# A change to a kernel

A Trainium2 kernel in Tile for eight cores. Each change is traced through the code before it is run; then its result is given, and at the end why.

## The inputs

From the reference program:

~~~python
kernel_name = 'mk_adaln_ffn_d1_seqx_r2_428bd9'
~~~

The reference program's inputs, by name, type and shape, before any split over the cores:

~~~text
x: bfloat16 [32, 128, 2048]
cond_128: bfloat16 [32, 128]
L0_cond_W0: bfloat16 [128, 128]
L0_cond_b0: bfloat16 [128]
L0_cond_W1: bfloat16 [128, 128]
L0_cond_b1: bfloat16 [128]
L0_cond_W2: bfloat16 [128, 8]
L0_cond_b2: bfloat16 [8]
L0_cond_weight: bfloat16 [8, 128, 128, 1]
L0_cond_bias_k: bfloat16 [8, 128]
L0_ffn_W_base: bfloat16 [2048, 2048]
L0_ffn_b_base: bfloat16 [2048]
L0_ffn_W_router: bfloat16 [8, 2048]
L0_ffn_b_router: bfloat16 [8]
L0_ffn_lora_A: bfloat16 [8, 2048, 16]
L0_ffn_lora_B: bfloat16 [8, 16, 2048]
~~~

## The kernel

This version passes the check below.

~~~python
import concourse.bass as bass
import concourse.tile as tile
from concourse import mybir
from concourse.libnrt import PhysicalAddress, logical_to_physical_core_id, get_dma_mask_from_physical
BF = mybir.dt.bfloat16
F32 = mybir.dt.float32
ALU = mybir.AluOpType
ACT = mybir.ActivationFunctionType
AX = mybir.AxisListType
ET = mybir.EngineType
RANKS = [list(range(8))]
S8 = ("core_a", "core_b", "hbm")
def input_shard_spec():
    return {
        "x": (S8, None, None),
        "cond_128": (S8, None),
        "L0_ffn_W_base": (None, S8),
        "L0_ffn_W_router": (None, S8),
        "L0_ffn_lora_A": (None, S8, None),
    }
def kernel(tc, ins, outs):
    nc = tc.nc
    out = outs[0]
    x = ins["x"]
    W = ins["L0_ffn_W_base"]
    NB, P, D = 4, 128, 2048
    NK = 16
    NL = 136
    DEP = mybir.DependencyInfo(mybir.DependencyClass.Sync, mybir.DependencyReason.DATA)
    from contextlib import ExitStack
    es = ExitStack()
    cst = es.enter_context(tc.sbuf_pool(name="cst", bufs=1))
    big = es.enter_context(tc.sbuf_pool(name="big", bufs=1))
    wrk = es.enter_context(tc.sbuf_pool(name="wrk", bufs=2))
    wrk1 = es.enter_context(tc.sbuf_pool(name="wrk1", bufs=1))
    pacc = es.enter_context(tc.psum_pool(name="pacc", bufs=4))
    py = es.enter_context(tc.psum_pool(name="py", bufs=2))
    pl = es.enter_context(tc.psum_pool(name="pl", bufs=1))
    ms = ExitStack()
    ms.enter_context(tc.manual_schedule())
    ident = cst.tile([P, P], BF, name="ident")
    nc.gpsimd.memset(ident[:], 0.0)
    nc.gpsimd.affine_select(out=ident[:], in_=ident[:], compare_op=ALU.not_equal, fill=1.0, base=0, pattern=[[-1, P]], channel_multiplier=1)
    condT = cst.tile([P, NB], BF, name="condT")
    w0 = cst.tile([P, P], BF, name="w0")
    b0 = cst.tile([P, 1], BF, name="b0")
    w1 = cst.tile([P, P], BF, name="w1")
    b1 = cst.tile([P, 1], BF, name="b1")
    w2 = cst.tile([P, 8], BF, name="w2")
    b2 = cst.tile([P, 8], BF, name="b2")
    bks = cst.tile([P, P], BF, name="bks")
    br = cst.tile([P, 8], BF, name="br")
    wk = cst.tile([P, 8, P], BF, name="wk")
    wr = cst.tile([8, 256], BF, name="wr")
    lb = cst.tile([P, D], BF, name="lb")
    bb = cst.tile([P, D], BF, name="bb")
    wn_all = big.tile([P, 16, 256], BF, name="wn_all")
    wn = [wn_all[:, a0:a0 + n, :] for a0, n in ((0, 2), (2, 2), (4, 4), (8, 4), (12, 4))]
    xb = [big.tile([P, D], BF, name=f"x{b}") for b in range(NB)]
    WID = (256, 256 + NL, 512, 512, 512)
    OFF = (0, 256, 512, 1024, 1536)
    send_all = big.tile([P, 2 * sum(WID)], BF, name="send_all")
    send = [send_all[:, 2 * sum(WID[:i]):2 * sum(WID[:i + 1])].rearrange("p (k c) -> p k c", k=2) for i in range(5)]
    WT = [big.tile([P, NK, w], BF, name=f"WT{i}") for i, w in enumerate(WID)]
    def load_wn(i):
        n = 128 * (2, 2, 4, 4, 4)[i]
        return nc.sync.dma_start(out=wn[i], in_=W[OFF[i]:OFF[i] + n, :].rearrange("(a p) d -> p a d", p=P))
    nc.gpsimd.dma_start(out=b1[:], in_=ins["L0_cond_b1"][:].rearrange("(p o) -> p o", o=1))
    nc.gpsimd.dma_start(out=w2[:], in_=ins["L0_cond_W2"][:, :])
    nc.gpsimd.dma_start(out=b2[:], in_=ins["L0_cond_b2"][:].rearrange("(o k) -> o k", o=1).to_broadcast([P, 8]))
    nc.sync.dma_start(out=condT[:], in_=ins["cond_128"][:, :].rearrange("b e -> e b"), allow_slow_non_contiguous=True)
    nc.scalar.dma_start(out=w0[:], in_=ins["L0_cond_W0"][:, :])
    nc.sync.dma_start(out=b0[:], in_=ins["L0_cond_b0"][:].rearrange("(p o) -> p o", o=1))
    nc.scalar.dma_start(out=w1[:], in_=ins["L0_cond_W1"][:, :])
    load_wn(0)
    nc.sync.dma_start(out=wk[:], in_=ins["L0_cond_weight"][:, :, :, :].rearrange("k o i u -> (k o i u)").rearrange("(p l i) -> p l i", p=P, l=8))
    nc.sync.dma_start(out=xb[0][:], in_=x[0, :, :])
    load_wn(1)
    bbr = cst.tile([P, D], BF, name="bbr")
    nc.sync.dma_start(out=bbr[0:1, :], in_=ins["L0_ffn_b_base"][:].rearrange("(o k) -> o k", o=1))
    cc_stack = ExitStack()
    NSLOT = 6
    st = big.tile([P, NSLOT, 7, 512], BF, name="st")
    cc = cc_stack.enter_context(tc.collective(replica_groups=RANKS, shared_outs=[t[:] for t in WT] + [st[:]], sems=5 + 20 + 16 + 2 + 5))
    nc.gpsimd.dma_start(
        out=bks[:],
        in_=ins["L0_cond_bias_k"][:, :].unsqueeze(1).to_broadcast([8, 16, P]),
    )
    nc.gpsimd.dma_start(out=wr[:], in_=ins["L0_ffn_W_router"][:, :])
    nc.gpsimd.dma_start(out=br[:], in_=ins["L0_ffn_b_router"][:].rearrange("(o k) -> o k", o=1).to_broadcast([P, 8]))
    body(tc, nc, ins, out, locals())
    ms.close()
    es.close()
def body(tc, nc, ins, out, env):
    from types import SimpleNamespace
    e = SimpleNamespace(**env)
    NB, P, D, NK, NL = e.NB, e.P, e.D, e.NK, e.NL
    cst, big, wrk, pacc, py, pl = e.cst, e.big, e.wrk, e.pacc, e.py, e.pl
    ident, wn, send, WT, xb, WID, OFF = e.ident, e.wn, e.send, e.WT, e.xb, e.WID, e.OFF
    zc = cst.tile([P, 1], F32, name="zc")
    nc.vector.memset(zc[:], 0.0)
    gd = cst.tile([P, 1], F32, name="gd")
    nc.scalar.activation(gd[:], zc[:], ACT.Gelu)
    one0 = cst.tile([P, P], BF, name="one0")
    nc.vector.memset(one0[:], 0.0)
    nc.vector.memset(one0[0:1, :], 1.0)
    ones8 = cst.tile([P, 8], F32, name="ones8")
    nc.vector.memset(ones8[:], 1.0)
    invk = cst.tile([P, 8], F32, name="invk")
    for k in range(8):
        nc.vector.memset(invk[:, k:k + 1], 1.0 / (k + 1))
    m16 = cst.tile([P, 16], F32, name="m16")
    nc.vector.tensor_reduce(out=m16[:], in_=ident[:].rearrange("p (k s) -> p s k", k=8), axis=AX.X, op=ALU.add)
    sel = cst.tile([P, 8], F32, name="sel")
    nc.vector.tensor_reduce(out=sel[:], in_=ident[:].rearrange("p (k s) -> p k s", k=8), axis=AX.X, op=ALU.add)
    def transpose_piece(i, evac):
        n = (2, 2, 4, 4, 4)[i]
        last = None
        pt = pacc.tile([P, 2, 512], BF, tag="acc", name="pt")
        for kk in range(2):
            for a in range(n):
                nc.tensor.transpose(pt[:, kk, a * P:(a + 1) * P], wn[i][:, a, kk * P:(kk + 1) * P], ident[:])
        dst = send[i][:, :, 0:n * P]
        if evac == "dve":
            last = nc.vector.tensor_copy(out=dst, in_=pt[:, :, 0:n * P])
        else:
            last = nc.scalar.copy(dst, pt[:, :, 0:n * P])
        return last
    cc_state = {}
    def held(dma, on):
        tc.add_manual_dep(dma.ins, on.ins.name, e.DEP, reason="keep the queue free for the gather")
    b0f = cst.tile([P, 1], F32, name="b0f")
    nc.vector.tensor_copy(out=b0f[:], in_=e.b0[:])
    b1f = cst.tile([P, 1], F32, name="b1f")
    nc.vector.tensor_copy(out=b1f[:], in_=e.b1[:])
    pwm = py.tile([P, P], F32, tag="py", name="pwm")
    def warm(n):
        for _ in range(n):
            nc.tensor.matmul(pwm[:], lhsT=one0[:], rhs=one0[:], start=True, stop=True)
    p1 = pl.tile([P, NB], F32, tag="lr", name="p1")
    nc.tensor.matmul(p1[:], lhsT=e.w0[:], rhs=e.condT[:], start=True, stop=True)
    h1 = cst.tile([P, NB], BF, name="h1")
    nc.scalar.activation(h1[:], p1[:], ACT.Gelu, bias=b0f[:])
    ev0 = transpose_piece(0, "dve")
    held(nc.sync.dma_start(out=xb[1][:], in_=e.x[1, :, :]), ev0)
    for kk in range(2):
        nc.sync.dma_start(
            out=send[1][:, kk, 256:384].rearrange("p (e r) -> p e r", e=8),
            in_=ins["L0_ffn_lora_A"][:, kk * P:(kk + 1) * P, :].rearrange("e p r -> p e r"),
        )
    nc.sync.dma_start(out=xb[2][:], in_=e.x[2, :, :])
    p2 = pl.tile([P, NB], F32, tag="rt", name="p2")
    nc.tensor.matmul(p2[:], lhsT=e.w1[:], rhs=h1[:], start=True, stop=True)
    h2 = cst.tile([P, NB], BF, name="h2")
    nc.scalar.activation(h2[:], p2[:], ACT.Gelu, bias=b1f[:])
    p3 = pl.tile([P, NB, 8], F32, tag="lr", name="p3")
    for b in range(NB):
        nc.tensor.matmul(p3[:, b, :], lhsT=h2[:, b:b + 1].to_broadcast([P, P]), rhs=e.w2[:], start=True, stop=True)
    warm(18)
    z = cst.tile([P, NB, 8], F32, name="z")
    nc.vector.tensor_tensor(out=z[:], in0=p3[:], in1=e.b2[:].unsqueeze(1).to_broadcast([P, NB, 8]), op=ALU.add)
    mx = cst.tile([P, NB], F32, name="mx")
    nc.vector.tensor_reduce(out=mx[:], in_=z[:], axis=AX.X, op=ALU.max)
    nc.vector.tensor_tensor(out=z[:], in0=z[:], in1=mx[:].unsqueeze(2).to_broadcast([P, NB, 8]), op=ALU.subtract)
    ex = cst.tile([P, NB, 8], F32, name="ex")
    nc.scalar.activation(ex[:], z[:], ACT.Exp)
    exs = cst.tile([P, NB, 8], F32, name="exs")
    nc.vector.tensor_tensor(out=exs[:], in0=ex[:], in1=sel[:].unsqueeze(1).to_broadcast([P, NB, 8]), op=ALU.mult)
    exo = cst.tile([P, NB], F32, name="exo")
    nc.vector.tensor_reduce(out=exo[:], in_=exs[:], axis=AX.X, op=ALU.add)
    am = cst.tile([P, NB, 16], BF, name="am")
    nc.vector.tensor_tensor(
        out=am[:], in0=exo[:].unsqueeze(2).to_broadcast([P, NB, 16]),
        in1=m16[:].unsqueeze(1).to_broadcast([P, NB, 16]), op=ALU.mult,
    )
    ssum = cst.tile([P, NB], F32, name="ssum")
    nc.vector.tensor_reduce(out=ssum[:], in_=ex[:], axis=AX.X, op=ALU.add)
    rs = cst.tile([P, NB], F32, name="rs")
    nc.vector.reciprocal(rs[:], ssum[:])
    pagg = pacc.tile([P, 8, NB, 16], F32, tag="acc", name="pagg")
    for l in range(8):
        nc.tensor.matmul(pagg[:, l, :, :].rearrange("p b s -> p (b s)"), lhsT=e.wk[:, l, :], rhs=am[:].rearrange("p b s -> p (b s)"), start=True, stop=True)
    pab = pacc.tile([P, NB, P], F32, tag="acc", name="pab")
    for b in range(NB):
        nc.tensor.matmul(pab[:, b, :], lhsT=am[:, b, 0:1].to_broadcast([P, P]), rhs=e.bks[:], start=True, stop=True)
    agg = [cst.tile([P, P], BF, name=f"agg{b}") for b in range(NB)]
    aggb = [cst.tile([P, P], BF, name=f"aggb{b}") for b in range(NB)]
    for b in range(NB):
        nc.vector.tensor_scalar(
            out=agg[b][:].rearrange("p (s l) -> p s l", l=8), in0=pagg[:, :, b, :].rearrange("p l s -> p s l"),
            scalar1=rs[:, b:b + 1], scalar2=None, op0=ALU.mult,
        )
        nc.scalar.activation(aggb[b][:], pab[:, b, :], ACT.Copy, scale=rs[:, b:b + 1])
    yT = [big.tile([P, NK, P], BF, name=f"yT{b}") for b in range(NB)]
    def y_group(b, g, act=False, pool=None):
        pk = (pool or py).tile([P, 4, P], F32, tag=("acc" if pool else "py"), name="pk")
        for q in range(4):
            k = 4 * g + q
            if act:
                nc.tensor.matmul(pk[:, q, :], lhsT=one0[:], rhs=aggb[b][:], start=True, stop=False)
            nc.tensor.matmul(pk[:, q, :], lhsT=xb[b][:, k * P:(k + 1) * P], rhs=agg[b][:], start=not act, stop=True)
        dst = yT[b][:, 4 * g:4 * g + 4, :]
        if act:
            nc.scalar.copy(dst, pk[:])
        else:
            nc.vector.tensor_tensor(out=dst, in0=pk[:], in1=aggb[b][:].unsqueeze(1).to_broadcast([P, 4, P]), op=ALU.add)
    def ys(b, at):
        return {k: (lambda g=g: y_group(b, g)) for k, g in at.items()}
    def add_residual(b, c0, c1, acc):
        return nc.vector.tensor_tensor(out=xb[b][:, c0:c1], in0=acc, in1=xb[b][:, c0:c1], op=ALU.add)
    def add_bias(b):
        nc.gpsimd.tensor_tensor(out=xb[b][:], in0=xb[b][:], in1=e.bb[:], op=ALU.add)
    def main_first(b, at={}):
        acc = pacc.tile([P, 512], F32, tag="acc", name="acc")
        for k in range(NK):
            if k in at:
                at[k]()
            nc.tensor.matmul(acc[:, 0:256], lhsT=yT[b][:, k, :], rhs=WT[0][:, k, :], start=(k == 0), stop=(k == NK - 1))
        return acc
    cc = e.cc
    def gather(i):
        inc = cc.remote_dma_broadcast_einops(
            WT[i][:].rearrange("p (r k) c -> p r (k c)", r=8),
            send[i].rearrange("p k c -> p (k c)"),
            remote_sem=cc.sems[i], repeat="R p f -> S p R f", local_sem=cc.sems[43 + i],
        )
        cc.wait_inc(cc.sems[i], inc, acquire=[WT[i][:]])
    whT = cst.tile([P, NB, P], BF, name="whT")
    def sparsemax(b, plr):
        zz = wrk.tile([P, 8], F32, name="zz")
        nc.vector.tensor_tensor(out=zz[:], in0=plr[:, 128:136], in1=e.br[:], op=ALU.add)
        so = wrk.tile([P, 8], F32, name="so")
        nc.vector.max(so[:], zz[:])
        cs = wrk.tile([P, 8], F32, name="cs")
        nc.vector.tensor_tensor_scan(cs[:], ones8[:], so[:], -1.0, ALU.mult, ALU.add)
        nc.vector.tensor_tensor(out=cs[:], in0=cs[:], in1=invk[:], op=ALU.mult)
        tau = wrk.tile([P, 1], F32, name="tau")
        nc.vector.tensor_reduce(out=tau[:], in_=cs[:], axis=AX.X, op=ALU.max)
        nc.vector.tensor_scalar(out=zz[:], in0=zz[:], scalar1=tau[:], scalar2=0.0, op0=ALU.subtract, op1=ALU.max)
        wh = wrk.tile([P, 8, 16], BF, name="wh")
        nc.vector.tensor_tensor(
            out=wh[:], in0=plr[:, 0:128].rearrange("p (e r) -> p e r", e=8),
            in1=zz[:].unsqueeze(2).to_broadcast([P, 8, 16]), op=ALU.mult,
        )
        return wh
    def wht(b, wh):
        pw = py.tile([P, P], BF, tag="py", name="pw")
        nc.tensor.transpose(pw[:], wh[:].rearrange("p e r -> p (e r)"), ident[:])
        nc.scalar.copy(whT[:, b, :], pw[:])
    def finish_first(b, acc):
        nc.tensor.matmul(acc[:, 256:512], lhsT=whT[:, b, :], rhs=e.lb[:, 256:512], start=False, stop=True)
        nc.tensor.matmul(acc[:, 0:256], lhsT=whT[:, b, :], rhs=e.lb[:, 0:256], start=True, stop=True)
        add_residual(b, 0, 512, acc[:])
    def sent(i):
        cc.wait_inc(
            cc.sems[43 + i], nc.gpsimd.remote_dma_broadcast_local_sem_inc,
            acquire_for_writing=[send[i]], block_collective=True,
        )
    HK = NK // 2
    wt1f = WT[1][:].rearrange("p k c -> p (k c)")
    tA = [
        WT[0][:].rearrange("p k c -> p (k c)").rearrange("p (k c) -> p k c", k=HK),
        wt1f[:, 0:4096].rearrange("p (k c) -> p k c", k=HK),
        WT[3][:, 0:HK, :],
        e.wn_all[:].rearrange("p a c -> p (a c)").rearrange("p (k c) -> p k c", k=HK),
    ]
    tB = [
        wt1f[:, 4096:6144].rearrange("p (k c) -> p k c", k=HK),
        e.send_all[:, 0:2048].rearrange("p (k c) -> p k c", k=HK),
        WT[4][:, 0:HK, 256:512],
        e.bbr[:].rearrange("p (k c) -> p k c", k=HK),
    ]
    def sub(dst, a, b):
        nc.vector.tensor_tensor(out=dst, in0=a, in1=b, op=ALU.subtract)
    class Cols:
        def __init__(self, o0, w, n0, n1, t, name):
            self.o0, self.w, self.t = o0, w, t
            self.b11, self.b21 = n0[:, 0:HK, :], n0[:, HK:NK, :]
            self.b12, self.b22 = n1[:, 0:HK, :], n1[:, HK:NK, :]
            self.lbd = cst.tile([P, w], BF, name="lbd" + name)
        def combine(self, i):
            t = self.t
            if i == 0:
                sub(t[0], self.b12, self.b11)
            elif i == 1:
                sub(t[1], self.b22, t[0])
            elif i == 2:
                sub(t[2], self.b22, self.b12)
            else:
                sub(t[3], self.b21, t[1])
                sub(self.lbd[:], e.lb[:, self.o0:self.o0 + self.w], e.lb[:, self.o0 + self.w:self.o0 + 2 * self.w])
    class Rows:
        def __init__(self, ba, bc):
            self.ba, self.bc = ba, bc
            self.a11, self.a12 = yT[ba][:, 0:HK, :], yT[ba][:, HK:NK, :]
            self.a21, self.a22 = yT[bc][:, 0:HK, :], yT[bc][:, HK:NK, :]
            s1, s2, s4 = [big.tile([P, HK, P], BF, name=f"s{i}{ba}") for i in (1, 2, 4)]
            self.s = [s1[:], s2[:], self.a21, s4[:]]
        def combine(self, *which):
            s = self.s
            for i in which:
                if i == 0:
                    nc.vector.tensor_tensor(out=s[0], in0=self.a21, in1=self.a22, op=ALU.add)
                else:
                    sub(s[i], *((s[0], self.a11), (self.a11, self.a21), (self.a12, s[1]))[i - 1])
    class Super:
        def __init__(self, rows, cols):
            self.r, self.c, self.w = rows, cols, cols.w
            self.bank = {}
            self.hooks = {}
        def prod(self, i, lhs, rhs, lora=None):
            w = self.w
            acc = pacc.tile([P, 512], F32, tag="acc", name="acc")
            self.bank[i] = acc[:, 0:w]
            for k in range(HK):
                for f in self.hooks.pop((i, k), ()):
                    f()
                nc.tensor.matmul(acc[:, 0:w], lhsT=lhs[:, k, :], rhs=rhs[:, k, :], start=(k == 0), stop=(lora is None and k == HK - 1))
            if lora is not None:
                nc.tensor.matmul(acc[:, 0:w], lhsT=whT[:, lora[0], :], rhs=lora[1], start=False, stop=True)
        def tmp(self, name):
            t = (e.wrk1 if name in ("t12", "t22") else wrk).tile([P, 512], F32, name=name)
            return t[:, 0:self.w]
        def cut(self, row, col):
            o0 = self.c.o0 + col * self.w
            return ((self.r.ba, self.r.bc)[row], o0, o0 + self.w)
        def xs(self, row, col):
            b, o0, o1 = self.cut(row, col)
            return xb[b][:, o0:o1]
        def lb(self, col):
            o0 = self.c.o0 + col * self.w
            return e.lb[:, o0:o0 + self.w]
        def add(self, dst, a, b):
            nc.vector.tensor_tensor(out=dst, in0=a, in1=b, op=ALU.add)
        def p1(self):
            self.prod(1, self.r.a11, self.c.b11)
            self.u = self.tmp("u")
            nc.scalar.copy(self.u, self.bank[1])
            self.t11 = self.tmp("t11")
            self.add(self.t11, self.u, self.xs(0, 0))
        def p2(self):
            self.prod(2, self.r.a12, self.c.b21, (self.r.ba, self.lb(0)))
            self.add(self.xs(0, 0), self.bank[2], self.t11)
        def p6(self):
            self.prod(6, self.r.s[1], self.c.t[1])
            self.add(self.u, self.bank[6], self.u)
            self.t12 = self.tmp("t12")
            self.add(self.t12, self.u, self.xs(0, 1))
        def p5(self):
            self.prod(5, self.r.s[0], self.c.t[0])
            self.add(self.t12, self.bank[5], self.t12)
            self.t22 = self.tmp("t22")
            self.add(self.t22, self.bank[5], self.xs(1, 1))
        def p7(self):
            self.prod(7, self.r.s[2], self.c.t[2], (self.r.bc, self.lb(1)))
            self.add(self.u, self.bank[7], self.u)
            self.add(self.xs(1, 1), self.t22, self.u)
            self.add(self.u, self.u, self.xs(1, 0))
        def p4(self):
            self.prod(4, self.r.a22, self.c.t[3], (self.r.bc, self.c.lbd[:]))
            self.add(self.xs(1, 0), self.bank[4], self.u)
        def p3(self):
            self.prod(3, self.r.s[3], self.c.b22, (self.r.ba, self.lb(1)))
            self.add(self.xs(0, 1), self.bank[3], self.t12)
    accs = {}
    whs = {}
    def main_second(b, at={}):
        acc = pacc.tile([P, 512], F32, tag="acc", name="acc")
        plr = pl.tile([P, NL], F32, tag=("lr", "rt")[b % 2], name="plr")
        for k in range(NK):
            if k in at:
                at[k]()
            nc.tensor.matmul(acc[:, 256:512], lhsT=yT[b][:, k, :], rhs=WT[1][:, k, 0:256], start=(k == 0), stop=False)
            nc.tensor.matmul(plr[:], lhsT=yT[b][:, k, :], rhs=WT[1][:, k, 256:392], start=(k == 0), stop=(k == NK - 1))
        accs[b] = acc
        whs[b] = sparsemax(b, plr)
    def first(b, at={}):
        acc = main_first(b, at)
        return add_residual(b, 0, 256, acc[:, 0:256])
    def lora_steps(b, k0, k1):
        return {k0: lambda: wht(b, whs[b]), k1: lambda: finish_first(b, accs[b])}
    def plan_of(cuts):
        plan = []
        unit = at = 0
        for cut in cuts:
            w = cut[2] - cut[1]
            plan.append((*cut, unit, at, at + w))
            at += w
            if at == 512:
                unit, at = unit + 1, 0
        return plan
    def exchange(plan, i0, i1, local):
        st = e.st
        arrive, credit = cc.sems[5:25], cc.sems[25:41]
        units = plan[-1][3] + 1
        for arm in tc.SwitchCoreId([ET.Pool, ET.SP], n=128):
            rank = arm.logical % 8
            base = arm.logical - rank
            phys0 = logical_to_physical_core_id(base)
            p0 = PhysicalAddress.from_phys(phys0)
            peers = [logical_to_physical_core_id(base + r) for r in range(1, 8)]
            bits = [bin(get_dma_mask_from_physical(ph, phys0)).count("1") for ph in peers]
            sent = 0
            for i, (b, o0, o1, u, s0, s1) in enumerate(plan):
                if not i0 <= i < i1:
                    continue
                slot = u % e.NSLOT
                if rank == 0:
                    nc.sync.dma_start(out=out[b, :, o0:o1], in_=xb[b][:, o0:o1])
                    cc.wait_inc(arrive[i], sum(bits), acquire=[st[:, slot, :, s0:s1]])
                    nc.sync.dma_start(
                        out=out[:, :, o0:o1].rearrange("(r b) t o -> b t r o", b=NB)[b, :, 1:8, :],
                        in_=st[:, slot, :, s0:s1],
                    )
                    if s1 == 512 and u + e.NSLOT < units:
                        for r in range(1, 8):
                            pa = PhysicalAddress.from_phys(peers[r - 1])
                            mask = get_dma_mask_from_physical(phys0, peers[r - 1])
                            cc.remote_sem_update(
                                credit[u], pid=pa.pnc, routing_id=pa.rid, dma_engine_mask=mask & -mask,
                                release=[st[:, slot, r - 1, :]], local_sem=local,
                            )
                            sent += 1
                else:
                    if s0 == 0 and u >= e.NSLOT:
                        cc.wait_inc(credit[u - e.NSLOT], 1, block_collective=True)
                    cc.remote_dma(
                        st[:, slot, rank - 1, s0:s1], xb[b][:, o0:o1], remote_sem=arrive[i],
                        pid=p0.pnc, routing_id=p0.rid,
                        dma_engine_mask=get_dma_mask_from_physical(peers[rank - 1], phys0),
                        local_sem=local,
                    )
                    sent += bits[rank - 1]
            if sent and local is not None:
                cc.wait_inc(local, sent, block_collective=True)
    gather(0)
    ev1 = transpose_piece(1, "act")
    pwr = pl.tile([P, 2, 8], BF, tag="rt", name="pwr")
    for kk in range(2):
        nc.tensor.transpose(pwr[:, kk, :], e.wr[:, kk * P:(kk + 1) * P], ident[0:8, 0:8])
    nc.scalar.copy(send[1][:, :, 384:392], pwr[:])
    y_group(0, 0)
    y_group(0, 1, True)
    y_group(0, 2, False, pacc)
    y_group(0, 3, True, pacc)
    for q in range(4):
        pb = (pacc, py)[q % 2].tile([P, 512], F32, tag=("acc", "py")[q % 2], name="pb")
        nc.tensor.matmul(pb[:], lhsT=one0[0:1, :], rhs=e.bbr[0:1, q * 512:(q + 1) * 512], start=True, stop=True)
        nc.scalar.copy(e.bb[:, q * 512:(q + 1) * 512], pb[:])
    r0 = first(0, ys(1, {10: 0, 13: 1}))
    held(nc.sync.dma_start(out=xb[3][:], in_=e.x[3, :, :]), r0)
    for i in range(2, 5):
        e.load_wn(i)
    nc.sync.dma_start(out=e.lb[:], in_=ins["L0_ffn_lora_B"][:, :, :].rearrange("e r o -> (e r) o"))
    gather(1)
    add_bias(0)
    first(1, {**ys(1, {0: 2, 4: 3}), **ys(2, {10: 0, 13: 1})})
    add_bias(1)
    first(2, ys(2, {0: 2, 4: 3}))
    add_bias(2)
    r01, r23 = Rows(0, 1), Rows(2, 3)
    cA = Cols(512, 512, WT[2][:], WT[3][:], tA, "A")
    cB = Cols(1536, 256, WT[4][:, :, 0:256], WT[4][:, :, 256:512], tB, "B")
    main_second(0)
    r01.combine(0, 1, 3)
    y_group(3, 0)
    transpose_piece(2, "act")
    gather(2)
    y_group(3, 1)
    transpose_piece(3, "dve")
    gather(3)
    y_group(3, 2)
    transpose_piece(4, "act")
    add_bias(3)
    first(3, ys(3, {2: 3}))
    main_second(1, lora_steps(0, 2, 8))
    r23.combine(0, 1)
    main_second(2, lora_steps(1, 11, 15))
    A01, A23, B01, B23 = Super(r01, cA), Super(r23, cA), Super(r01, cB), Super(r23, cB)
    plan = plan_of(
        [(b, 0, 512) for b in range(NB)]
        + [A01.cut(0, 0), A23.cut(0, 0), A01.cut(1, 1), A01.cut(1, 0), A01.cut(0, 1)]
        + [A23.cut(1, 1), A23.cut(1, 0), A23.cut(0, 1)]
        + [t.cut(*rc) for t in (B01, B23) for rc in ((0, 0), (1, 1), (1, 0), (0, 1))]
    )
    for i in range(3):
        sent(i)
    exchange(plan, 0, 2, None)
    gather(4)
    cA.combine(0)
    main_second(3, lora_steps(2, 11, 15))
    r23.combine(3)
    steps3 = lora_steps(3, 5, 7)
    A01.hooks = {(1, k): [f] for k, f in steps3.items()}
    A01.p1()
    r01.combine(2)
    A23.p1()
    A01.p2()
    cA.combine(1)
    A23.p2()
    cA.combine(2)
    cA.combine(3)
    A01.p6()
    A01.p5()
    A01.p7()
    r23.combine(2)
    A01.p4()
    A01.p3()
    cB.combine(0)
    A23.p6()
    cB.combine(1)
    A23.p5()
    A23.p7()
    cB.combine(2)
    A23.p4()
    cB.combine(3)
    A23.p3()
    for t in (B01, B23):
        t.p1()
        t.p6()
        t.p2()
        t.p5()
        t.p7()
        t.p4()
        t.p3()
    exchange(plan, 2, len(plan), cc.sems[42])
    for i in (3, 4):
        sent(i)
    e.cc_stack.close()
~~~

## The check

Each version is built for the chip and then run in the instruction-level simulator with its race detector on. The run must end, and the outputs must be finite and agree with the reference within bounds. A version can fail by a data race, a semaphore race, a deadlock, NaN or inf, wrong values, a read of memory that it has not written, or a refusal by the build. The simulator fills memory that was never written with NaN and refuses most reads of bytes that still belong to an earlier tile. Tile gives a tile its slot at its first write; tiles of one tag take their slots in the order in which the code first writes them, while other ready work may be reordered; a deadlock over slots is found when the kernel is built.

## Change 1, to the kernel above

~~~diff
--- before.py
+++ after.py
@@ -400,7 +400,7 @@
             p0 = PhysicalAddress.from_phys(phys0)
             peers = [logical_to_physical_core_id(base + r) for r in range(1, 8)]
             bits = [bin(get_dma_mask_from_physical(ph, phys0)).count("1") for ph in peers]
-            sent = 0
+            sent = 0 if rank == 0 or i0 == 0 else bits[rank - 1]
             for i, (b, o0, o1, u, s0, s1) in enumerate(plan):
                 if not i0 <= i < i1:
                     continue
@@ -431,7 +431,7 @@
                         local_sem=local,
                     )
                     sent += bits[rank - 1]
-            if sent and local is not None:
+            if i1 == len(plan):
                 cc.wait_inc(local, sent, block_collective=True)
     gather(0)
     ev1 = transpose_piece(1, "act")
@@ -461,8 +461,8 @@
     r01, r23 = Rows(0, 1), Rows(2, 3)
     cA = Cols(512, 512, WT[2][:], WT[3][:], tA, "A")
     cB = Cols(1536, 256, WT[4][:, :, 0:256], WT[4][:, :, 256:512], tB, "B")
+    r01.combine(0, 1, 3)
     main_second(0)
-    r01.combine(0, 1, 3)
     y_group(3, 0)
     transpose_piece(2, "act")
     gather(2)
@@ -471,11 +471,10 @@
     gather(3)
     y_group(3, 2)
     transpose_piece(4, "act")
+    first(3, ys(3, {2: 3}))
     add_bias(3)
-    first(3, ys(3, {2: 3}))
     main_second(1, lora_steps(0, 2, 8))
     r23.combine(0, 1)
-    main_second(2, lora_steps(1, 11, 15))
     A01, A23, B01, B23 = Super(r01, cA), Super(r23, cA), Super(r01, cB), Super(r23, cB)
     plan = plan_of(
         [(b, 0, 512) for b in range(NB)]
@@ -483,10 +482,11 @@
         + [A23.cut(1, 1), A23.cut(1, 0), A23.cut(0, 1)]
         + [t.cut(*rc) for t in (B01, B23) for rc in ((0, 0), (1, 1), (1, 0), (0, 1))]
     )
+    exchange(plan, 0, 1, cc.sems[42])
+    gather(4)
     for i in range(3):
         sent(i)
-    exchange(plan, 0, 2, None)
-    gather(4)
+    main_second(2, lora_steps(1, 11, 15))
     cA.combine(0)
     main_second(3, lora_steps(2, 11, 15))
     r23.combine(3)
@@ -523,7 +523,7 @@
         t.p7()
         t.p4()
         t.p3()
-    exchange(plan, 2, len(plan), cc.sems[42])
+    exchange(plan, 1, len(plan), cc.sems[42])
     for i in (3, 4):
         sent(i)
     e.cc_stack.close()
~~~

### Trace

1. The hunks in order.
 - `sent` starts at `bits[rank - 1]` for ranks 1 to 7 when `i0 != 0`, and at 0 for rank 0.
 - The wait on `local` now runs only when `i1 == len(plan)`.
 - `r01.combine(0, 1, 3)` moves ahead of `main_second(0)` (yT[0], yT[1], s tiles).
 - `add_bias(3)` moves behind `first(3, ...)` (xb[3]).
 - `main_second(2, lora_steps(1, 11, 15))` moves behind the sends (tags acc, lr, wh; xb[1]).
 - The early exchange becomes `(plan, 0, 1, cc.sems[42])`, and `gather(4)` precedes `sent(0..2)`.
 - The late exchange covers 1 to `len(plan)`.

2. The plan by hand. Four first cuts of 512 give units 0 to 3. Eight A cuts of 512 give units 4 to 11. Eight B cuts of 256 fill units 12 to 15. So `len(plan)` is 20 and `units` is 16; `arrive` has 20 semaphores and `credit` 16, and the indices fit.

3. Ranks 1 to 7 on `cc.sems[42]`. The first call sends entry 0 with `local_sem=local`, adding `bits[rank - 1]`, and skips the wait because i1 is 1. The second call starts `sent` at that same number and adds it for entries 1 to 19, making 20 times `bits[rank - 1]`. Raised and awaited totals agree. Closed for these ranks.

4. Rank 0 on the same semaphore: does it raise nothing in the first call? For entry 0, u = 0, s0 = 0, s1 = 512, and `if s1 == 512 and u + e.NSLOT < units` is 6 < 16, which is true. The loop `for r in range(1, 8)` issues seven `cc.remote_sem_update(... local_sem=local)`, and local is now `cc.sems[42]`, no longer None. Each counts one by `sent += 1`, with the single-engine mask `mask & -mask`. That count of 7 is dropped when the call ends, since `if i1 == len(plan)` is false.

5. Rank 0 in the second call: `sent = 0 if rank == 0 ...` starts it at 0. Credits go out for units 1 to 9 (9 + 6 = 15 < 16; unit 10 gives 16 < 16, false), so 9 × 7 = 63. `cc.wait_inc(local, 63, block_collective=True)` therefore faces 70 increments. In the earlier text the first call passed None, so its 14 credits never touched the semaphore and its late wait, for units 2 to 9, was exact at 56.

6. Does anything order the first seven before the last 63? No wait on `local` stands between the calls. The arrivals on `arrive[i]` show peers' data landing, not the local completion of rank 0's credits. A peer's wait on `credit[0]` also proves nothing about every update's local increment. The DMA page of the Trainium skill warns that two transfers in flight sharing a semaphore can let a later one's increments fill an earlier one's count. Here any 63 of 70 can satisfy the wait, leaving seven unordered with it. This is a fault.

7. Can rank 0 hang instead? The wait asks for fewer than are raised, so it is eventually met. Credits: peers wait on `credit[u - e.NSLOT]` from unit 6, and credit 0 is raised in the first call. Peers send entry 0 before `gather(4)`, so rank 0's wait on `arrive[0]` needs nothing from its own gather. No cycle shows.

8. Is the data in the early send final? Entry 0 is `xb[0][:, 0:512]`. `finish_first(0)` sits at k = 8 of `main_second(1, lora_steps(0, 2, 8))`, still ahead of the exchange. Entry 1 needs `finish_first(1)`, now after it, but entry 1 moved to the final exchange. Closed.

9. The combine move: `combine(0, 1, 3)` reads yT[0] and yT[1], whose last groups are in `first(1, {**ys(1, {0: 2, 4: 3}), ...})`, and writes only s1, s2, s4. `main_second(0)` only reads yT[0]. Closed.

10. The bias move: `y_group(3, 3)` now reads xb[3] before the bias is added; the residual and the bias still both reach columns 0 to 256. Sound, and matches blocks 0 to 2.

11. The `main_second(2)` move: no tile of tags acc, lr or wh is first written between its old and new places, so these keep their order. `send_all[:, 0:2048]` is overwritten only in `cB.combine(1)`, after `sent(0..2)`. `gather(4)` reads send[4], outside those columns. Closed.

12. Weighing: the only fault is rank 0's missing seven in its final wait, present on every schedule because the counts are fixed by the code. The forecast is a semaphore race on `cc.sems[42]` at rank 0; a clean finish would need the detector to overlook an undercounted wait.

Verdict before the run: it fails with a semaphore race (chance of passing: 6 in 100).

### Result

The version failed with a semaphore race.

~~~text
concourse.bass_interp.WorkerRaceCondition: Worker process crashed during simulation: 1 (exit code 1)
Worker 1 raised bass_rust.SemaphoreRace: Pool (I-7899) waits for semaphore $143 collective_42_88 >= 63, which can be met by Pool (I-650) (incremented it to 1), Pool (I-651) (incremented it to 2), Pool (I-652) (incremented it to 3), Pool (I-653) (incremented it to 4), Pool (I-654) (incremented it to 5), Pool (I-655) (incremented it to 6), Pool (I-656) (incremented it to 7), Pool (I-1499) (incremented it to 8), Pool (I-1500) (incremented it to 9), Pool (I-1501) (incremented it to 10), Pool (I-1502) (incremented it to 11), Pool (I-1503) (incremented it to 12), Pool (I-1504) (incremented it to 13) [cut]
~~~

## Trying a fix

Steps 4 to 6 found it: the wait for 63 on collective_42_88 is rank 0's late `cc.wait_inc(local, sent, block_collective=True)`. I-650 to I-656 are the first call's seven credits, and I-1499 begins the late ones. The starting count must carry seven for rank 0.

~~~diff
--- before.py
+++ after.py
@@ -401,5 +401,5 @@
             peers = [logical_to_physical_core_id(base + r) for r in range(1, 8)]
             bits = [bin(get_dma_mask_from_physical(ph, phys0)).count("1") for ph in peers]
-            sent = 0 if rank == 0 or i0 == 0 else bits[rank - 1]
+            sent = 0 if i0 == 0 else (7 if rank == 0 else bits[rank - 1])
             for i, (b, o0, o1, u, s0, s1) in enumerate(plan):
                 if not i0 <= i < i1:
~~~

Rank 0 now waits for 7 + 63 = 70, all that it raises on the semaphore, so no increment is left uncounted. Ranks 1 to 7 keep 20 times `bits[rank - 1]`. No tile or order changes. The remaining risk is a second fault behind the first, in `gather(4)` ahead of `sent(0..2)` or in the moved `main_second(2)`; the trace's steps 7 to 11 hold against it. Chance of passing: 91 in 100.

The patched version passed the check.

The pass confirms that 70 is rank 0's full count; the patched version was not run on a chip. The patch cures the undercount, adds no wait beyond the seven increments that the existing wait now also counts, and gives up no part of the change. It fits only a split at entry 1: with `i0` at 2, rank 0 would need 14 and the other ranks `2 * bits[rank - 1]`, so that line would need mending again. No run tested the moved hunks alone.

## Why change 1 failed

An increment that a wait leaves uncounted is safe when it is ordered after the wait, or after the increments that the wait counted. Rank 0's updates have neither order here, so the total must be exact; this follows from how the race detector judges a wait for at least a count. In the passing kernel the early call passed None, and the late wait matched units 2 to 9 exactly.

On a chip only the checker objects: the wait has no `acquire=`, and no printed line reads or rewrites data on the strength of it.

The trace in hindsight. Steps 4 and 5 decided it and hold: recounted, the plan has 20 entries and 16 units, and the late call gives credits for units 1 to 9. The pass of the patched version supports steps 7 to 11, since it keeps the moved `combine`, `add_bias(3)` and `main_second(2)`, though only together. No second fault showed.

To carry over. When a semaphore's wait is deferred from one call to a later one, recount for each rank every increment raised in the earlier call, since a sender and a credit giver raise different numbers, and check that the final wait asks for the full sum, unless every increment it leaves out is ordered after the wait or after the increments that it counts.
